# A change to a kernel

A Trainium2 kernel in raw Bass. Each change is traced through the code before it is run; then its result is given, and at the end why.

## The inputs

From the reference program:

~~~python
kernel_name = 'mk_recurrent_d1_jaxref_r4_ec451e'
_drawn_inputs = setup_inputs
def setup_inputs(seed: int=0):
    np.random.seed(seed)
    _w = jnp.asarray
    def _L0_attn_setup():
        import jax, jax.numpy as jnp
        import numpy as np
        B, S, D = (4, 512, 256)
        key = jax.random.key(seed)
        kx, kq, kk, kv = jax.random.split(key, 4)
        bound = float(np.sqrt(6.0 / (D + D)))
        return {'x': jax.random.normal(kx, (B, S, D), dtype=jnp.float32), 'WQ': jax.random.uniform(kq, (D, D), jnp.float32, -bound, bound), 'WK': jax.random.uniform(kk, (D, D), jnp.float32, -bound, bound), 'WV': jax.random.uniform(kv, (D, D), jnp.float32, -bound, bound)}
    _L0_attn_in = _L0_attn_setup()
    def _L0_ffn_setup():
        import jax, jax.numpy as jnp
        import numpy as np
        E = 8
        G = 4
        LG = 2
        TOPK = 2
        ROUTE_SCALE = 1.0
        def _grouped_mm(x, w, counts):
            counts = counts.astype(jnp.int32)
            if hasattr(jax.lax, 'ragged_dot'):
                return jax.lax.ragged_dot(x, w, counts)
            offs = jnp.cumsum(counts)
            eid = jnp.searchsorted(offs, jnp.arange(x.shape[0]), side='right')
            oh = jax.nn.one_hot(eid, w.shape[0], dtype=x.dtype)
            return jnp.einsum('nd,ne,edh->nh', x, oh, w)
        key = jax.random.key(seed)
        ks = jax.random.split(key, 8)
        bs, slen, dim, hid, shid = (2, 512, 256, 128, 256)
        std = 0.02
        return {'x': jax.random.normal(ks[0], (bs, slen, dim), jnp.float32), 'w_gate': jax.random.normal(ks[1], (E, dim), jnp.float32) * std, 'w1': jax.random.normal(ks[2], (E, dim, hid), jnp.float32) * std, 'w2': jax.random.normal(ks[3], (E, hid, dim), jnp.float32) * std, 'w3': jax.random.normal(ks[4], (E, dim, hid), jnp.float32) * std, 'sw1': jax.random.normal(ks[5], (shid, dim), jnp.float32) * std, 'sw2': jax.random.normal(ks[6], (dim, shid), jnp.float32) * std, 'sw3': jax.random.normal(ks[7], (shid, dim), jnp.float32) * std, 'expert_bias': jnp.zeros((E,), jnp.float32)}
    _L0_ffn_in = _L0_ffn_setup()
    _d = {'L0_attn_x': _L0_attn_in['x'], 'L0_attn_WQ': _L0_attn_in['WQ'], 'L0_attn_WK': _L0_attn_in['WK'], 'L0_attn_WV': _L0_attn_in['WV'], 'L0_ffn_w_gate': _L0_ffn_in['w_gate'], 'L0_ffn_w1': _L0_ffn_in['w1'], 'L0_ffn_w2': _L0_ffn_in['w2'], 'L0_ffn_w3': _L0_ffn_in['w3'], 'L0_ffn_sw1': _L0_ffn_in['sw1'], 'L0_ffn_sw2': _L0_ffn_in['sw2'], 'L0_ffn_sw3': _L0_ffn_in['sw3'], 'L0_ffn_expert_bias': _L0_ffn_in['expert_bias']}
    _x0 = _d['L0_attn_x']
    _d['L0_attn_x'] = jax.random.normal(jax.random.fold_in(jax.random.key(seed), 1), (8, 512, 256), dtype=_x0.dtype)
    del _x0
    return _d
def setup_inputs(seed=0):
    import zlib
    import numpy as np
    out = dict(_drawn_inputs(seed))
    spreads = {'L0_ffn_expert_bias': (0.0, 0.8)}
    factors = {'L0_attn_WQ': 8.0,
     'L0_attn_WK': 8.0,
     'L0_attn_WV': 8.0,
     'L0_ffn_w_gate': 8.0,
     'L0_ffn_w1': 8.0,
     'L0_ffn_w2': 8.0,
     'L0_ffn_w3': 8.0,
     'L0_ffn_sw1': 8.0,
     'L0_ffn_sw2': 8.0,
     'L0_ffn_sw3': 8.0}
    for name, (base, spread) in spreads.items():
        noise = np.random.default_rng([zlib.crc32(name.encode()), seed]).standard_normal(out[name].shape)
        drawn = base * np.exp(spread * noise) if base else spread * noise
        out[name] = jnp.asarray(drawn.astype(out[name].dtype))
    for name, factor in factors.items():
        out[name] = (out[name] * factor).astype(out[name].dtype)
    return out
~~~

## The kernel

This version passes the check below. Parts that the changes do not touch are left out, as marked.

~~~python
from contextlib import ExitStack
import concourse.bass as bass
import concourse.mybir as mybir
F32 = mybir.dt.float32
F32R = mybir.dt.float32r
BF16 = mybir.dt.bfloat16
ALU = mybir.AluOpType
ACT = mybir.ActivationFunctionType
AX = mybir.AxisListType
P = 128
EPS = 1e-5
MASKED = -3.0e38
DROPPED = 1.0e38
def build(nc, x, WQ, WK, WV, w_gate, w1, w2, w3, sw1, sw2, sw3, expert_bias, out):
    B, S, D = x.shape
# ... lines 16 to 28 left out
    with ExitStack() as ctx:
# ... lines 30 to 33 left out
        bank = [ctx.enter_context(nc.psum_tensor(f"bank{i}", [P, 512], F32)) for i in range(8)]
# ... lines 35 to 43 left out
        before = sb("before", [P, G, G])
# ... lines 45 to 63 left out
        x_ring = sb("x_ring", [P, 2, T, D])
# ... lines 65 to 79 left out
        qT = arena[:, XT + VV:XT + VV + QT].rearrange("p (h c s) -> p h c s", h=2, c=C)
        pT = arena[:, XT + VV + QT:].rearrange("p (r h s) -> p r h s", r=2, h=2)
        SW, HT, SS, OH, PO = 2 * 3 * C * D, 2 * C * S, 2 * RG * 2 * H, RG * P, 2 * RG * PAIRS
        assert SW + HT + SS + 2 * OH + PO + P <= XT + VV + QT + PT
        part_end = [0]
        def part(n):
            part_end[0] += n
            return arena[:, part_end[0] - n:part_end[0]]
        swT = part(SW).rearrange("p (h w c d) -> p h w c d", h=2, w=3, c=C)
        A_stack = part(P)
        assert part_end[0] <= XT + VV // 2
        hT = part(HT).rearrange("p (h c s) -> p h c s", h=2, c=C)
        silu_split = part(SS).rearrange("p (g r h d) -> p g r h d", g=2, r=RG, h=2)
        one_hot_T = part(2 * OH).rearrange("p (g s) -> p g s", g=2)
        pair_one_hot = part(PO).rearrange("p (g r s) -> p g r s", g=2, r=RG)
        A_T = sb("A_T", [P, P], F32R)
        B_T = sb("B_T", [P, PAIRS])
        xn8 = sb("xn8", [P, C, 8])
        w13_flat = w13[:, :, :, :, :].rearrange("p a e c h -> p (a e c h)")
        h_silu = w13_flat[:, 0:C * S].rearrange("p (c s) -> p c s", c=C)
        h_full = w13_flat[:, C * S:2 * C * S].rearrange("p (c s) -> p c s", c=C)
        gate = w13_flat[:, 2 * C * S:3 * C * S].rearrange("p (t d) -> p t d", t=T)
        row_silu = w13_flat[:, 3 * C * S:4 * C * S].rearrange("p (g r d) -> p g r d", g=2, r=RG)
        w_rows = sb("w_rows", [P, NR])
        pair_rows = sb("pair_rows", [P, NR], BF16)
        gs = sb("gs", [P, NT, G])
        l_max = sb("l_max", [P, NT])
        l_sum = sb("l_sum", [P, NT])
        l_inv = sb("l_inv", [P, NT])
        raw_flat = raw_qkv[:, :, :, :].rearrange("p n c d -> p (n c d)")
        RT = NT * E
        ra, rb, rc, rs = [raw_flat[:, n * RT:(n + 1) * RT].rearrange("p (t e) -> p t e", e=E) for n in range(4)]
        scratch_end = [4 * RT]
        def scratch(n):
            scratch_end[0] += n
            return raw_flat[:, scratch_end[0] - n:scratch_end[0]]
        beats = scratch(T * G * 2 * G).rearrange("p (t g u h) -> p t g u h", t=T, g=G, u=2)
        rank = scratch(T * G).rearrange("p (t g) -> p t g", t=T)
        left = scratch(T * E).rearrange("p (t e) -> p t e", t=T)
        best = scratch(T * E).rearrange("p (t e) -> p t e", t=T)
        picked = scratch(T * K * E).rearrange("p (t k e) -> p t k e", t=T, k=K)
        w_picked = scratch(T * K * E).rearrange("p (t k e) -> p t k e", t=T, k=K)
        largest = scratch(T)
        e_of = sb("e_of", [P, NT, K])
        at_least = sb("at_least", [P, NT, K, E], BF16)
        ends = sb("ends", [P, E])
        at_or_past = raw_flat[:, 0:NR * (E - 1)].rearrange("p (r e) -> p r e", e=E - 1)
        g_of = raw_flat[:, 2 * RT:2 * RT + NR]
        sum_w, pair_out = raw_flat[:, 0:H], raw_flat[:, H:H + PAIRS]
        names = """x0_half0 x0_half1 w_loaded x_loaded out_stored last_stored experts_loaded
            const_part const_ready wq_turned wq_ready wk_ready m_summed m_hi_ready m_ready wvg_hi wvg_ready gate_turned
            stats_part stats_done rstd_part rstd_done centered xn0_tiles xn_done x_turned x_hi x_lo xT_copied
            v_summed v_hi v_lo logits_kept q_summed q_hi q_lo scores_done max_done exp_done
# ... lines 133 to 141 stand in the diff
        block = ctx.enter_context(nc.Block())
        LOOP1 = B - 2
        LAST_PIECES = (slice(0, 2), slice(2, 3), slice(3, 4))
        WARM_UP = 18
        ROUTE = 20
        ROUTED = 2 + ROUTE * B
        def sequence(i):
            return 0 if isinstance(i, int) and i == B - 1 else i + 1
        @block.sync
        def _(sp):
            def load_x(b, slot_b):
                sp.dma_start(x_ring[:, slot_b % 2, :, :], x_v[b, :, :, :]).then_inc(s["x_loaded"], 16)
            for half in range(2):
                t2 = slice(2 * half, 2 * half + 2)
                sp.dma_start(x_ring[:, 0, t2, :], x_v[0, :, t2, :]).then_inc(s[f"x0_half{half}"], 16)
            for n, w in enumerate((WQ, WK)):
                sp.dma_start(raw_qkv[:, n, :, :], w.rearrange("(c p) k -> p c k", p=P)).then_inc(s["wqk_loaded"], 16)
            sp.dma_start(raw_qkv[:, 2, :, :], WV.rearrange("(c p) k -> p c k", p=P)).then_inc(s["w_loaded"], 16)
            sp.dma_start(raw_gate[:, :], w_gate).then_inc(s["w_loaded"], 16)
            sp.dma_start(bias_bc[:, :], expert_bias.unsqueeze(0).to_broadcast([P, E])).then_inc(s["bias_loaded"], 16)
            load_x(1, 1)
            def copy_xT(b):
                sp.wait_ge(s["x_lo"], C * (b + 1))
                for h, dst in enumerate((xT_hi_all, xT_lo_all)):
                    sp.dma_start(dst[:, b, :, :].bitcast(F32), xT[:, h, :, :].bitcast(F32)).then_inc(s["xT_copied"], 16)
            def step(b):
                sp.wait_ge(s["xn_done"], b + 1)
                sp.wait_ge(s["x_loaded"], 16 * b + 16)
                load_x(b + 2, b)
                copy_xT(b)
            step(0)
            for n, w in enumerate((sw1, sw3, sw2)):
                sp.dma_start(raw_sw[:, n, :, :], w.rearrange("(c p) k -> p c k", p=P)).then_inc(s["experts_loaded"], 16)
            for n, w in enumerate((w1, w3)):
                sp.dma_start(w13[:, n, :, :, :], w.rearrange("e (c p) h -> p e c h", p=P)).then_inc(s["experts_loaded"], 16)
            sp.dma_start(w2_sb[:, :, :], w2.rearrange("e h d -> h e d")).then_inc(s["experts_loaded"], 16)
            with sp.Fori(1, LOOP1) as b:
# ... lines 179 to 207 stand in the diff
            def made(ins):
                ins.then_inc(s["const_part"], 1)
            made(nc.gpsimd.memset(ident[:, :], 0.0))
            made(nc.gpsimd.memset(causal_bf[:, :], 0.0))
            made(nc.gpsimd.memset(before[:, :, :], 1.0))
            made(nc.gpsimd.memset(neg_half[:, :], -0.5))
            made(nc.gpsimd.memset(eps[:, :], EPS))
            made(nc.gpsimd.memset(zero_bf[:, :], 0.0))
            made(nc.gpsimd.memset(ones_bf[:, :], 1.0))
            pool.wait_ge(s["const_part"], 7)
            made(nc.gpsimd.affine_select(out=ident[:, :], in_=ident[:, :], compare_op=ALU.not_equal, fill=1.0, base=0,
                                         pattern=[[-1, P]], channel_multiplier=1))
            made(nc.gpsimd.affine_select(out=causal_bf[:, :], in_=causal_bf[:, :], compare_op=ALU.is_ge, fill=MASKED,
                                         base=0, pattern=[[-1, P]], channel_multiplier=1))
            made(nc.gpsimd.affine_select(out=before[:, :, :], in_=before[:, :, :], compare_op=ALU.is_ge, fill=0.0, base=-1,
                                         pattern=[[1, G], [-1, G]], channel_multiplier=0))
            pool.wait_ge(s["const_part"], 10)
            nc.gpsimd.tensor_copy(ident_bf[:, :], ident[:, :]).then_inc(s["const_ready"], 1)
            def rstd_of(b):
                pool.wait_ge(s["stats_done"], b + 1)
                nc.gpsimd.tensor_tensor(var_eps[:, :], mv[:, :, 1], eps[:, :], ALU.add).then_inc(s["rstd_part"], 1)
                pool.wait_ge(s["rstd_part"], b + 1)
                if not isinstance(b, int) or b > 0:
                    pool.wait_ge(s["xn_done"], b)
                nc.gpsimd.tensor_tensor(rstd[:, :], var_eps[:, :], neg_half[:, :], ALU.pow).then_inc(s["rstd_done"], 1)
            def normalise(n, half):
                t2 = slice(2 * half, 2 * half + 2)
                if half == 0:
                    pool.wait_ge(s["x_turned"], C * n)
                nc.gpsimd.tensor_tensor(xn[:, t2, :], x_ring[:, n % 2, t2, :], mv[:, t2, 0:1].to_broadcast([P, 2, D]),
                                        ALU.subtract).then_inc(s["centered"], 1)
                pool.wait_ge(s["centered"], 2 * n - 3 + half)
                ins = nc.gpsimd.tensor_tensor(xn[:, t2, :], xn[:, t2, :], rstd[:, t2].unsqueeze(2).to_broadcast([P, 2, D]),
                                              ALU.mult)
                if half == 1:
                    ins.then_inc(s["xn_done"], 1)
            def iota(dst, pattern, base, mult):
                nc.gpsimd.iota(dst, pattern=pattern, base=base, channel_multiplier=mult,
                               allow_small_or_imprecise_dtypes=True).then_inc(s["const_ready"], 1)
            rstd_of(0)
            iota(iota_e[:, :], [[1, E]], 0, 0)
            iota(iota_em[:, :], [[1, E]], -8, 0)
            iota(iota_pair[:, :], [[1, PAIRS]], -8, 0)
            iota(row_id[:, :, :], [[K * P, NT], [1, K]], 0, K)
            iota(partition[:, :], [[0, 1]], -8, 1)
            def keep_logits(b):
                pool.wait_ge(s["v_lo"], T * (b + 1))
                nc.gpsimd.tensor_tensor(logits[:, bass.ds(b * T, T), :], v_ring[:, b % 2, 0, :, D:VG].bitcast(F32),
                                        v_ring[:, b % 2, 1, :, D:VG].bitcast(F32), ALU.add).then_inc(s["logits_kept"], 1)
            def shift_logits(b):
                tiles = bass.ds(b * T, T)
                pool.wait_ge(s["logits_max"], b + 1)
                nc.gpsimd.tensor_tensor(ra[:, tiles, :], logits[:, tiles, :], l_max[:, tiles].unsqueeze(2).to_broadcast([P, T, E]),
                                        ALU.subtract).then_inc(s["shifted"], 1)
            def score(b):
                tiles = bass.ds(b * T, T)
                pool.wait_ge(s["inv_sum"], b + 1)
                nc.gpsimd.tensor_tensor(rc[:, tiles, :], rb[:, tiles, :], l_inv[:, tiles].unsqueeze(2).to_broadcast([P, T, E]),
                                        ALU.mult).then_inc(s["scored"], 1)
                pool.wait_ge(s["scored"], 3 * b + 1)
                nc.gpsimd.tensor_tensor(rs[:, tiles, :], rc[:, tiles, :], bias_bc[:, :].unsqueeze(1).to_broadcast([P, T, E]),
                                        ALU.add).then_inc(s["scored"], 1)
                pool.wait_ge(s["scored"], 3 * b + 2)
                both = rs[:, tiles, :].rearrange("p t (g u) -> p t g u", u=2)
                nc.gpsimd.tensor_tensor(gs[:, tiles, :], both[:, :, :, 0], both[:, :, :, 1], ALU.add).then_inc(s["scored"], 1)
            rstd_of(1)
            keep_logits(0)
            pool.wait_ge(s["bias_loaded"], 16)
            with pool.Fori(0, LOOP1) as b:
                shift_logits(b)
                rstd_of(b + 2)
                normalise(b + 2, 0)
                normalise(b + 2, 1)
                score(b)
                keep_logits(b + 1)
            shift_logits(B - 2)
            score(B - 2)
            keep_logits(B - 1)
# ... lines 286 to 301 stand in the diff
                return nc.tensor.matmul(dst, lhsT, rhs, start=start, stop=stop, skip_group_check=True, **kw)
            def split_products(dst, terms, onto=False):
                last = len(terms) - 1
                for n, (lh, ll, rh, rl) in enumerate(terms):
                    mm(dst, lh, rh, n == 0 and not onto, False)
                    mm(dst, lh, rl, False, False)
                    ins = mm(dst, ll, rh, False, n == last)
                return ins
            pe.wait_ge(s["const_part"], 7)
            for _ in range(WARM_UP):
                mm(bank[7][:, 0:D], zero_bf[:, 0:P], zero_bf[:, :], True, True)
            pe.wait_ge(s["const_ready"], 1)
            pe.wait_ge(s["wqk_loaded"], 16 * 2)
            for n in range(2):
                for kc in range(C):
                    for dc in range(C):
                        ins = nc.tensor.transpose(bank[n][:, kc * D + dc * P:kc * D + (dc + 1) * P],
                                                  raw_qkv[:, n, dc, kc * P:(kc + 1) * P], ident[:, :])
                ins.then_inc(s["wq_turned"], 1)
            pe.wait_ge(s["w_loaded"], 16 * 2)
            for dc in range(C):
                ins = nc.tensor.transpose(bank[2][:, dc * E:(dc + 1) * E], raw_gate[:, dc * P:(dc + 1) * P], ident[0:E, 0:E])
            ins.then_inc(s["gate_turned"], 1)
            sc_bank, pt_bank, pv_bank, v_bank, x_bank = bank[0:2], bank[2:4], bank[4], bank[5], bank[6:8]
            first_v_banks = [bank[5], bank[4], bank[2], bank[3]]
            def turn_x0():
                for t in range(T):
                    if t < T - 1:
                        pe.wait_ge(s["xn0_tiles"], t + 1)
                    else:
                        pe.wait_ge(s["xn_done"], 1)
                    for c in range(C):
                        ins = nc.tensor.transpose(x_bank[c][:, t * P:(t + 1) * P], xn[:, t, c * P:(c + 1) * P], ident[:, :])
                        if t == T - 1:
                            ins.then_inc(s["x_turned"], 1)
            def turn_x(b, c):
                pe.wait_ge(s["xn_done"], b + 1)
                if not isinstance(b, int) or b > 0:
                    pe.wait_ge(s["q_lo"], C * b)
                for t in range(T):
                    ins = nc.tensor.transpose(x_bank[c][:, t * P:(t + 1) * P], xn[:, t, c * P:(c + 1) * P], ident[:, :])
                ins.then_inc(s["x_turned"], 1)
            def values(b, t):
                tok = slice(t * P, (t + 1) * P)
                dst = v_bank
                if isinstance(b, int) and b == 0:
                    dst = first_v_banks[t]
# ... lines 349 to 359 left out
            def scores(b, i):
# ... lines 361 to 363 left out
                if i >= 2 or not isinstance(b, int) or b > 0:
# ... lines 365 to 371 left out
            def turn_probs(b, i):
                pe.wait_ge(s["exp_done"], T * b + i + 1)
                if i >= 2 or not isinstance(b, int) or b > 0:
# ... lines 375 to 378 left out
            def weigh(b, i):
                pe.wait_ge(s["pT_lo"], T * b + i + 1)
                if i > 0 or not isinstance(b, int) or b > 0:
# ... lines 382 to 424 left out
            with pe.Fori(1, LOOP1) as b:
# ... lines 426 to 429 left out
            def turn_sw(n):
                if n == 0:
                    pe.wait_ge(s["experts_loaded"], 16 * 6)
# ... lines 433 to 466 left out
            h1_bank, h3_bank, o_bank, bc_bank, g_bank, acc_bank = bank[0:2], bank[2:4], bank[4], bank[5], bank[6], bank[7]
            def hidden(i, hc, w, dst, done):
                b = sequence(i)
                if not isinstance(i, int) or i > 0:
                    pe.wait_ge(s["h_mult_done"], C * i + hc - (C - 1))
# ... lines 472 to 474 left out
            def routed_out():
                mm(o_bank[:, 0:D], zero_bf[:, 0:P], zero_bf[:, :], True, False)
                pe.wait_ge(s["pairs_ready"], 1)
                for g in range(E):
                    mm(o_bank[0:8, 0:D], pair_out[:, g * 8:(g + 1) * 8], w2_sb[:, g, :], False, False)
# ... lines 480 to 483 left out
            def shared_out(i, half):
                if half == 0:
                    pe.wait_ge(s["h_lo"], C * (i + 1))
                if half == 1 or not isinstance(i, int) or 0 < i < B - 1:
                    pe.wait_ge(s["gate_done"], 2 * i + half)
                for u in range(2):
                    ins = out_tile(2 * half + u, o_bank[:, u * D:(u + 1) * D], onto=isinstance(i, int) and i == B - 1 and u == 0)
                ins.then_inc(s["o_done"], 1)
            def spread_pairs(i, g):
                if g == 1 or not isinstance(i, int) or i > 0:
# ... lines 494 to 498 left out
            def gather(i, g):
                pe.wait_ge(s["one_hot_done"], 2 * i + g + 1)
                if g == 1 or not isinstance(i, int) or i > 0:
# ... lines 502 to 517 left out
            hidden(0, 0, 0, h1_bank, "h1_done")
# ... lines 519 to 525 left out
            hidden(0, 0, 1, h3_bank, "h3_done")
# ... lines 527 to 529 left out
            hidden(0, 1, 0, h1_bank, "h1_done")
# ... lines 531 to 534 left out
            hidden(0, 1, 1, h3_bank, "h3_done")
# ... lines 536 to 539 left out
            def step2(i):
                hidden(i, 0, 0, h1_bank, "h1_done")
                hidden(i, 0, 1, h3_bank, "h3_done")
                spread_pairs(i, 0)
                shared_out(i - 1, 0)
                accumulate(i - 1, 0)
                gather(i, 0)
                spread_pairs(i, 1)
                hidden(i, 1, 0, h1_bank, "h1_done")
                shared_out(i - 1, 1)
                gather(i, 1)
                hidden(i, 1, 1, h3_bank, "h3_done")
                accumulate(i - 1, 1)
            with pe.Fori(1, B - 1) as i:
                step2(i)
# ... lines 555 to 557 left out
            hidden(i, 0, 0, h1_bank, "h1_done")
            hidden(i, 0, 1, h3_bank, "h3_done")
# ... lines 560 to 564 left out
            hidden(i, 1, 0, h1_bank, "h1_done")
            hidden(i, 1, 1, h3_bank, "h3_done")
# ... lines 567 to 569 left out
            pe.wait_ge(s["sum_ready"], 1)
            nc.tensor.transpose(bc_bank[:, 0:PAIRS], sum_w[0:PAIRS, :], ident[0:PAIRS, 0:PAIRS]).then_inc(s["sum_turned"], 1)
            pe.wait_ge(s["gate_done"], 2 * i)
# ... lines 573 to 575 left out
            for t, dst in ((2, g_bank), (3, bc_bank)):
                out_tile(t, dst[:, 0:D]).then_inc(s["last_tile_done"], 1)
        @block.scalar
        def _(act):
# ... lines 580 to 583 left out
            def x_high(b, c):
                if not isinstance(b, int) or b > 0:
# ... lines 586 to 590 left out
            def v_high(b, t):
                src = first_v_banks[t] if isinstance(b, int) and b == 0 else v_bank
                act.wait_ge(s["v_summed"], T * b + t + 1)
                copy(v_ring[:, b % 2, 0, t, :], src[:, 0:VG]).then_inc(s["v_hi"], 1)
            def q_high(b, c):
                act.wait_ge(s["q_summed"], C * b + c + 1)
                if c == 0 and (not isinstance(b, int) or b > 0):
                    act.wait_ge(s["scores_done"], T * b)
                copy(qT[:, 0, c, :], x_bank[c][:, :]).then_inc(s["q_hi"], 1)
            def soft(b, i):
                act.wait_ge(s["max_done"], T * b + i + 1)
                if i >= 2 or not isinstance(b, int) or b > 0:
                    act.wait_ge(s["p_turned"], T * b + i - 1)
                if not isinstance(b, int) or b > 0:
# ... lines 605 to 608 left out
            def p_high(b, i):
                act.wait_ge(s["p_turned"], T * b + i + 1)
                if i >= 2 or not isinstance(b, int) or b > 0:
# ... lines 612 to 622 left out
            act.wait_ge(s["w_loaded"], 16 * 2)
# ... lines 624 to 664 left out
            with act.Fori(1, LOOP1) as b:
# ... lines 666 to 675 left out
            soft(b, 1)
            exp_logits(b)
            p_high(b, 0)
            sw_high(0)
            soft(b, 2)
            p_high(b, 1)
            sw_high(1)
            soft(b, 3)
            keep_attn(b, 0)
            p_high(b, 2)
            sw_high(2)
            p_high(b, 3)
            keep_attn(b, 1)
            keep_attn(b, 2)
            act.wait_ge(s["tables_summed"], 4)
            copy(A_T[:, 0:PAIRS], x_bank[0][:, 0:PAIRS]).then_inc(s["a_split"], 1)
            keep_attn(b, 3)
            act.wait_ge(s["a_turned"], 1)
            copy(A_stack, x_bank[0][:, 0:P]).then_inc(s["a_ready"], 1)
            h1_bank, h3_bank, o_bank, bc_bank, g_bank, acc_bank = bank[0:2], bank[2:4], bank[4], bank[5], bank[6], bank[7]
            def silu_hidden(i, hc):
                act.wait_ge(s["h1_done"], C * i + hc + 1)
                if not isinstance(i, int) or i > 0:
                    act.wait_ge(s["h_mult_done"], C * i + hc - (C - 1))
                nc.scalar.activation(h_silu[:, hc, :], h1_bank[hc][:, :], ACT.Silu).then_inc(s["h_silu_done"], 1)
            def h_high(i, hc):
                act.wait_ge(s["h_mult_done"], C * i + hc + 1)
                if not isinstance(i, int) or i > 0:
                    act.wait_ge(s["o_done"], 2 * i)
                copy(hT[:, 0, hc, :], h_full[:, hc, :]).then_inc(s["h_hi"], 1)
            def silu_rows(i, g):
                act.wait_ge(s["route"], ROUTED)
                act.wait_ge(s["gathered"], 2 * i + g + 1)
                if not isinstance(i, int) or i > 0:
                    act.wait_ge(s["rows_lo"], 2 * i + g - 1)
                for j in range(RG):
                    r = g * RG + j
                    nc.scalar.activation(row_silu[:, g, j, :], g_bank[:, j * H:(j + 1) * H], ACT.Silu,
                                         scale=w_rows[:, bass.ds(i * RB + r, 1)]).then_inc(s["rows_silu"], 1)
            def rows_high(i, g):
                act.wait_ge(s["rows_silu"], RB * i + RG * (g + 1))
                if not isinstance(i, int) or i > 0:
                    act.wait_ge(s[f"accumulated{g}"], i)
                for j in range(RG):
                    weight = w_rows[:, :].rearrange("p (t k) -> p t k", k=K)[:, bass.ds(i * T + (g * RG + j) // K, 1), j % K]
                    ins = copy(silu_split[:, g, j, 0, :], row_silu[:, g, j, :], scale=weight)
# ... lines 722 to 730 stand in the diff
            silu_rows(0, 0)
            silu_hidden(0, 1)
            rows_high(0, 0)
            silu_rows(0, 1)
            h_high(0, 1)
            rows_high(0, 1)
            def step2(i):
                silu_hidden(i, 0)
                silu_out(i - 1, 0)
                silu_rows(i, 0)
                rows_high(i, 0)
                silu_hidden(i, 1)
                silu_rows(i, 1)
                silu_out(i - 1, 1)
# ... lines 745 to 751 stand in the diff
            silu_rows(i, 0)
            rows_high(i, 0)
            silu_rows(i, 1)
            silu_out(i - 1, 0)
            rows_high(i, 1)
            silu_hidden(i, 1)
            silu_out(i - 1, 1)
            h_high(i, 0)
            h_high(i, 1)
            silu_out(i, 0)
            for t, src in ((2, g_bank), (3, bc_bank)):
                act.wait_ge(s["last_tile_done"], t - 1)
                nc.scalar.activation(gate[:, t, :], src[:, 0:D], ACT.Silu).then_inc(s["last_gate_done"], 1)
        @block.vector
        def _(dve):
            sc_bank, pt_bank, pv_bank, v_bank, x_bank = bank[0:2], bank[2:4], bank[4], bank[5], bank[6:8]
            first_v_banks = [bank[5], bank[4], bank[2], bank[3]]
            def low(dst, src, high):
                return nc.vector.tensor_tensor(dst, src, high.bitcast(F32), ALU.subtract)
            def stats(b, t):
                if isinstance(b, int) and b == 0:
                    dve.wait_ge(s[f"x0_half{t // 2}"], 16)
                elif t == 0:
                    dve.wait_ge(s["x_loaded"], 16 * (b + 1) - 16)
                if t == T - 1 and (not isinstance(b, int) or b > 2):
                    dve.wait_ge(s["centered"], 2 * b - 4)
                ins = nc.vector.bn_stats(bn[:, t, :], x_ring[:, b % 2, t, :])
                if t == T - 1:
                    ins.then_inc(s["stats_part"], 1)
            def mean_var(b):
                dve.wait_ge(s["const_ready"], 1)
                dve.wait_ge(s["stats_part"], b + 1)
                if not isinstance(b, int) or b > 0:
                    dve.wait_ge(s["rstd_part"], b)
                for t in range(T):
                    ins = nc.vector.bn_aggr(mv[:, t, :], bn[:, t, :])
                ins.then_inc(s["stats_done"], 1)
            def scale_x(b, t):
                if t == 0:
                    dve.wait_ge(s["rstd_done"], b + 1)
                    if b > 0:
                        dve.wait_ge(s["x_turned"], C * b)
                ins = nc.vector.tensor_scalar(xn[:, t, :], x_ring[:, b, t, :], mv[:, t, 0:1], rstd[:, t:t + 1],
                                              ALU.subtract, ALU.mult)
                if t == T - 1:
                    ins.then_inc(s["xn_done"], 1)
                elif b == 0:
# ... lines 799 to 802 left out
            def v_low(b, t):
                src = first_v_banks[t] if isinstance(b, int) and b == 0 else v_bank
# ... lines 805 to 817 left out
            def invert(b, i):
                dve.wait_ge(s["exp_done"], T * b + i + 1)
                if not isinstance(b, int) or b > 0:
# ... lines 821 to 826 left out
            def logits_sum(b):
                dve.wait_ge(s["route_exp"], b + 1)
                tiles = bass.ds(b * T, T)
                nc.vector.tensor_reduce(l_sum[:, tiles], rb[:, tiles, :], AX.X, ALU.add).then_inc(s["inv_part"], 1)
            def logits_inv(b):
                dve.wait_ge(s["inv_part"], b + 1)
                tiles = bass.ds(b * T, T)
                nc.vector.reciprocal(l_inv[:, tiles], l_sum[:, tiles]).then_inc(s["inv_sum"], 1)
            def route(b, k):
# ... lines 836 to 844 left out
                elif k == 2:
                    ins = nc.vector.tensor_tensor(beats[:, :, :, 1, :], beats[:, :, :, 1, :],
                                                  before[:, :, :].unsqueeze(1).to_broadcast([P, T, G, G]), ALU.mult)
                elif k == 3:
                    ins = nc.vector.tensor_reduce(rank, beats.rearrange("p t g u h -> p t g (u h)"), AX.X, ALU.add)
                elif k == 4:
                    ins = nc.vector.tensor_scalar(rank, rank, 2.0, -DROPPED, ALU.is_ge, ALU.mult)
                elif k == 5:
                    ins = nc.vector.tensor_tensor(left.rearrange("p t (g u) -> p t g u", u=2), scores.rearrange("p t (g u) -> p t g u", u=2),
                                                  rank.unsqueeze(3).to_broadcast([P, T, G, 2]), ALU.add)
                elif k in (6, 12):
                    ins = nc.vector.tensor_reduce(largest, left, AX.X, ALU.max)
                elif k in (7, 13):
                    ins = nc.vector.tensor_tensor(best, left, largest.unsqueeze(2).to_broadcast([P, T, E]), ALU.is_equal)
                elif k in (8, 14):
                    ins = nc.vector.scalar_tensor_tensor(out=best, in0=best, scalar=-8.0, in1=iota_e[:, :].unsqueeze(1).to_broadcast([P, T, E]),
                                                         op0=ALU.mult, op1=ALU.add)
                elif k in (9, 15):
                    ins = nc.vector.tensor_reduce(e_of[:, tiles, expert], best, AX.X, ALU.min)
                elif k in (10, 16):
                    ins = nc.vector.tensor_tensor(picked[:, :, expert, :], iota_em[:, :].unsqueeze(1).to_broadcast([P, T, E]),
                                                  e_of[:, tiles, expert:expert + 1].to_broadcast([P, T, E]), ALU.is_equal)
                elif k == 11:
                    ins = nc.vector.scalar_tensor_tensor(out=left, in0=picked[:, :, 0, :], scalar=-DROPPED, in1=left, op0=ALU.mult, op1=ALU.add)
                elif k == 17:
                    ins = nc.vector.tensor_tensor(w_picked, picked, rc[:, tiles, :].unsqueeze(2).to_broadcast([P, T, K, E]), ALU.mult)
                elif k == 18:
                    ins = nc.vector.tensor_reduce(w_rows[:, bass.ds(b * RB, RB)].rearrange("p (t k) -> p t k", k=K), w_picked, AX.X, ALU.add)
                elif k == 19:
# ... lines 874 to 890 left out
            nc.vector.tensor_tensor(pair_of_partition[:, :], partition[:, :], upper[:, :], ALU.add).then_inc(s["route"], 1)
# ... lines 892 to 912 left out
            def step(b, norm=True):
                p = b + 1
                n = b + 2
                routes = not isinstance(b, int) or b > 0
# ... lines 917 to 972 left out
            with dve.Fori(1, LOOP1) as b:
# ... lines 974 to 989 left out
            nc.vector.tensor_tensor(xn8[:, :, :], xT_hi_all[:, 0, :, 0:8].bitcast(F32), xT_lo_all[:, 0, :, 0:8].bitcast(F32),
                                    ALU.add).then_inc(s["xn8_ready"], 1)
# ... lines 992 to 1023 left out
            low(A_T[:, PAIRS:P], x_bank[0][:, 0:PAIRS], A_T[:, 0:PAIRS]).then_inc(s["a_split"], 1)
            for k in range(5, ROUTE):
                route(b, k)
            dve.wait_ge(s["counted"], 1)
            nc.vector.tensor_reduce(ends[:, :], bank[5][:, 0:P].rearrange("p (r e) -> p e r", e=E), AX.X, ALU.add
                                    ).then_inc(s["route"], 1)
            dve.wait_ge(s["route"], ROUTED + 1)
            nc.vector.tensor_tensor(at_or_past, row_id[:, :, :].rearrange("p t k -> p (t k)").unsqueeze(2).to_broadcast([P, NR, E - 1]),
                                    ends[:, 0:E - 1].unsqueeze(1).to_broadcast([P, NR, E - 1]), ALU.is_ge).then_inc(s["route"], 1)
            dve.wait_ge(s["route"], ROUTED + 2)
            nc.vector.tensor_reduce(g_of, at_or_past, AX.X, ALU.add).then_inc(s["route"], 1)
            dve.wait_ge(s["route"], ROUTED + 3)
            nc.vector.scalar_tensor_tensor(out=pair_rows[:, :], in0=g_of, scalar=float(E),
                                           in1=e_of[:, :, :].rearrange("p t k -> p (t k)"),
                                           op0=ALU.mult, op1=ALU.add).then_inc(s["rows_ready"], 1)
            h1_bank, h3_bank, o_bank, bc_bank, g_bank, acc_bank = bank[0:2], bank[2:4], bank[4], bank[5], bank[6], bank[7]
            def pair_one_hots(i, g):
                if not isinstance(i, int) or i > 0:
                    dve.wait_ge(s[f"accumulated{g}"], i)
                elif g == 0:
                    dve.wait_ge(s["rows_ready"], 1)
                nc.vector.tensor_tensor(pair_one_hot[:, g, :, :], iota_pair[:, :].unsqueeze(1).to_broadcast([P, RG, PAIRS]),
                                        pair_rows[:, bass.ds(i * RB + g * RG, RG)].unsqueeze(2).to_broadcast([P, RG, PAIRS]),
                                        ALU.is_equal).then_inc(s["pair_one_hot_done"], 1)
            def one_hot(i, g):
                dve.wait_ge(s["bc_done"], 2 * i + g + 1)
                if not isinstance(i, int) or i > 0:
                    dve.wait_ge(s["gathered"], 2 * i + g - 1)
                nc.vector.tensor_scalar(one_hot_T[:, g, :], bc_bank[:, :], pair_of_partition[:, 0:1], None,
                                        ALU.is_equal).then_inc(s["one_hot_done"], 1)
            def h_mult(i, hc):
                dve.wait_ge(s["h_silu_done"], C * i + hc + 1)
                dve.wait_ge(s["h3_done"], C * i + hc + 1)
                if not isinstance(i, int) or i > 0:
                    dve.wait_ge(s["h_lo"], C * i + hc + 1 - C)
                nc.vector.tensor_tensor(h_full[:, hc, :], h3_bank[hc][:, :], h_silu[:, hc, :], ALU.mult).then_inc(s["h_mult_done"], 1)
            def h_low(i, hc):
                dve.wait_ge(s["h_hi"], C * i + hc + 1)
                low(hT[:, 1, hc, :], h_full[:, hc, :], hT[:, 0, hc, :]).then_inc(s["h_lo"], 1)
            def rows_low(i, g):
                dve.wait_ge(s["rows_hi"], 2 * i + g + 1)
                for j in range(RG):
                    ins = nc.vector.scalar_tensor_tensor(out=silu_split[:, g, j, 1, :], in0=row_silu[:, g, j, :],
                                                         scalar=w_rows[:, bass.ds(i * RB + g * RG + j, 1)],
                                                         in1=silu_split[:, g, j, 0, :].bitcast(F32),
                                                         op0=ALU.mult, op1=ALU.subtract)
                ins.then_inc(s["rows_lo"], 1)
# ... lines 1071 to 1077 stand in the diff
            one_hot(0, 0)
            one_hot(0, 1)
            h_low(0, 0)
            dve.wait_ge(s["tables_summed"], 8)
            nc.vector.tensor_copy(B_T[:, :], bank[7][:, 0:PAIRS]).then_inc(s["b_kept"], 1)
            h_mult(0, 1)
            rows_low(0, 0)
            h_low(0, 1)
            pair_one_hots(0, 1)
            def step2(i):
                one_hot(i, 0)
                rows_low(i - 1, 1)
                gate_attn(i - 1, 0).then_inc(s["gated"], 1)
                one_hot(i, 1)
                h_mult(i, 0)
                pair_one_hots(i, 0)
                rows_low(i, 0)
                h_mult(i, 1)
                gate_attn(i - 1, 1).then_inc(s["gated"], 1)
                h_low(i, 0)
                pair_one_hots(i, 1)
                h_low(i, 1)
            with dve.Fori(1, B - 1) as i:
                step2(i)
            i = B - 1
            one_hot(i, 0)
            pair_one_hots(i, 0)
            rows_low(i - 1, 1)
            one_hot(i, 1)
            h_mult(i, 0)
            pair_one_hots(i, 1)
            rows_low(i, 0)
            gate_attn(i - 1, 0).then_inc(s["gated"], 1)
            rows_low(i, 1)
            h_mult(i, 1)
            dve.wait_ge(s["accumulated0"], B)
            dve.wait_ge(s["accumulated1"], B)
            nc.vector.tensor_reduce(sum_w[0:PAIRS, :], acc_bank[0:PAIRS, 0:2 * H].rearrange("p (h d) -> p d h", h=2),
                                    AX.X, ALU.add).then_inc(s["sum_ready"], 1)
            dve.wait_ge(s["sum_turned"], 1)
            nc.vector.tensor_tensor(pair_out, bc_bank[:, 0:PAIRS], B_T[:, :], ALU.mult).then_inc(s["pairs_ready"], 1)
# ... lines 1119 to 1125 stand in the diff
                    dve.wait_ge(s["gate_done"], 2 * i + 1)
                else:
                    dve.wait_ge(s["last_gate_done"], n)
                nc.vector.tensor_tensor(gate[:, tiles, :], gate[:, tiles, :], attn_all[:, tiles, :], ALU.mult).then_inc(s["last_gated"], 1)
            def plus_x(n):
                tiles = LAST_PIECES[n]
                slot = x_ring[:, i % 2, tiles, :]
                dve.wait_ge(s["last_gated"], n + 1)
                nc.vector.tensor_tensor(slot, slot, gate[:, tiles, :], ALU.add).then_inc(s["last_summed"], 1)
            times_attn(0)
            times_attn(1)
            plus_x(1)
            times_attn(2)
            plus_x(2)
NAMES = ["L0_attn_x", "L0_attn_WQ", "L0_attn_WK", "L0_attn_WV", "L0_ffn_w_gate", "L0_ffn_w1", "L0_ffn_w2", "L0_ffn_w3",
         "L0_ffn_sw1", "L0_ffn_sw2", "L0_ffn_sw3", "L0_ffn_expert_bias"]
def kernel(**inputs):
    import numpy as np
    import concourse.bacc as bacc
    from concourse.bass_utils import run_bass_kernel_spmd
    nc = bacc.Bacc("TRN2", target_bir_lowering=False, num_devices=1)
    arrays, args = {}, []
    for name in NAMES:
        a = np.ascontiguousarray(inputs[name])
        arrays[f"in_{name}"] = a
        args.append(nc.dram_tensor(f"in_{name}", a.shape, mybir.dt.from_np(a.dtype), kind="ExternalInput").ap())
    out = nc.dram_tensor("out", inputs["L0_attn_x"].shape, F32, kind="ExternalOutput").ap()
    build(nc, *args, out)
    r = run_bass_kernel_spmd(nc, [arrays], core_ids=[0])
    return r.results[0]["out"]
~~~

## The check

Each version is built for the chip and then run in the instruction-level simulator with its race detector on. The run must end, and the outputs must be finite and agree with the reference within bounds. A version can fail by a data race, a semaphore race, a deadlock, NaN or inf, wrong values, a read of memory that it has not written, or a refusal by the build. The simulator fills memory that was never written with NaN and refuses most reads of bytes that still belong to an earlier tile. The race detector takes semaphore waits and drains, with what follows from them, as order. Queue order serves between TensorE's matmuls and transposes, except in the row-tile case below; on another engine it does not order a compute instruction's write after an earlier compute instruction's read, whatever the distance. It also counts as data races, when nothing orders them, two engines on one PSUM bank and 32-partition quadrant, reads included; two matmuls from different row tiles of one tiling mode into one bank and quadrant; and two Pool instructions in which different Q7 cores both read or both write the same 16 partitions, the cores being counted from each operand's start partition. A wait on an engine's compute instruction covers its earlier compute instructions. Most reads of SBUF or PSUM bytes last written under another tensor's name are refused, padding included.

## Change 1, to the kernel above

~~~diff
--- before.py
+++ after.py
@@ -133,9 +133,9 @@
             p_turned pT_hi pT_lo pv_done inv_done attn_kept
             sw_turned sw_hi sw_ready xn8_ready tables_summed b_kept a_split a_turned a_ready
             route logits_max shifted route_exp inv_sum scored counted rows_ready
-            h1_done h3_done h_silu_done h_mult_done h_hi h_lo o_done gate_done gated summed
+            h1_done h3_done h_silu_done h_mult_done h_hi h_lo o_done gate_done gated summed0 summed1
             bc_done one_hot_done gathered rows_silu rows_hi rows_lo pair_one_hot_done accumulated0 accumulated1
-            inv_part wqk_loaded sum_ready sum_turned pairs_ready last_tile_done last_gate_done last_gated last_summed bias_loaded""".split()
+            inv_part wqk_loaded sum_ready sum_turned pairs_ready last_tile_done last_gate_done last_gated last_added last_summed bias_loaded""".split()
         s = {n: sem(n) for n in names}
         x_v = x.rearrange("b (t p) d -> b p t d", p=P)
         out_v = out.rearrange("b (t p) d -> b p t d", p=P)
@@ -179,29 +179,22 @@
                 step(b)
             copy_xT(B - 2)
             copy_xT(B - 1)
-            def reload_x(i):
-                sp.wait_ge(s["x_loaded"], 16 * (B + i - 1))
-                load_x(sequence(i), i)
-            sp.wait_ge(s["xn_done"], B)
-            reload_x(0)
-            reload_x(1)
             def store(i):
-                sp.wait_ge(s["summed"], i + 1)
+                sp.wait_ge(s[f"summed{i % 2}"], 16 * (i // 2 + 1))
                 sp.dma_start(out_v[sequence(i), :, :, :], x_ring[:, i % 2, :, :]).then_inc(s["out_stored"], 16)
-                sp.wait_ge(s["out_stored"], 16 * (i + 1))
-            with sp.Fori(0, B - 3) as i:
+            for i in range(B - 2):
                 store(i)
-                reload_x(i + 2)
-            store(B - 3)
-            reload_x(B - 1)
+            sp.wait_ge(s["out_stored"], 16 * (B - 2))
+            load_x(sequence(B - 1), B - 1)
             store(B - 2)
             for n in (1, 0, 2):
                 tiles = LAST_PIECES[n]
                 if n == 0:
-                    sp.wait_ge(s["summed"], B)
+                    sp.wait_ge(s["last_added"], 1)
                 else:
                     sp.wait_ge(s["last_summed"], n)
                 sp.dma_start(out_v[0, :, tiles, :], x_ring[:, (B - 1) % 2, tiles, :]).then_inc(s["last_stored"], 16)
+            sp.wait_ge(s["out_stored"], 16 * (B - 1))
             sp.wait_ge(s["last_stored"], 16 * len(LAST_PIECES))
         @block.gpsimd
         def _(pool):
@@ -286,16 +279,14 @@
             shift_logits(B - 1)
             score(B - 1)
             def add_x(i):
-                pool.wait_ge(s["x_loaded"], 16 * (B + i))
                 pool.wait_ge(s["gated"], 2 * (i + 1))
-                slot = x_ring[:, i % 2, :, :]
-                nc.gpsimd.tensor_tensor(slot, slot, gate[:, :, :], ALU.add).then_inc(s["summed"], 1)
-            with pool.Fori(0, B - 1) as i:
+                pool.dma_start(x_ring[:, i % 2, :, :], x_v[sequence(i), :, :, :], accum_op=ALU.add).then_inc(s[f"summed{i % 2}"], 16)
+            for i in range(B - 1):
                 add_x(i)
-            pool.wait_ge(s["x_loaded"], 16 * (2 * B - 1))
+            pool.wait_ge(s["x_loaded"], 16 * B)
             pool.wait_ge(s["last_gated"], 1)
             slot = x_ring[:, (B - 1) % 2, LAST_PIECES[0], :]
-            nc.gpsimd.tensor_tensor(slot, slot, gate[:, LAST_PIECES[0], :], ALU.add).then_inc(s["summed"], 1)
+            nc.gpsimd.tensor_tensor(slot, slot, gate[:, LAST_PIECES[0], :], ALU.add).then_inc(s["last_added"], 1)
         @block.tensor
         def _(pe):
             def mm(dst, lhsT, rhs, start, stop, **kw):
@@ -722,9 +713,12 @@
                 ins.then_inc(s["rows_hi"], 1)
             def silu_out(i, half):
                 act.wait_ge(s["o_done"], 2 * i + half + 1)
-                if not isinstance(i, int) or i > 0:
-                    act.wait_ge(s["summed"], i)
-                nc.scalar.activation(gate[:, 2 * half:2 * half + 2, :].rearrange("p t d -> p (t d)"), o_bank[:, :],
+                if isinstance(i, int) and i < 2:
+                    act.wait_ge(s["xn_done"], B - 1 + i)
+                elif not isinstance(i, int) or i < B - 1:
+                    act.wait_ge(s["out_stored"], 16 * (i - 1))
+                to = gate if isinstance(i, int) and i == B - 1 else x_ring[:, i % 2, :, :]
+                nc.scalar.activation(to[:, 2 * half:2 * half + 2, :].rearrange("p t d -> p (t d)"), o_bank[:, :],
                                      ACT.Silu).then_inc(s["gate_done"], 1)
             silu_hidden(0, 0)
             h_high(0, 0)
@@ -745,7 +739,9 @@
                 h_high(i, 0)
                 h_high(i, 1)
                 rows_high(i, 1)
-            with act.Fori(1, B - 1) as i:
+            step2(1)
+            step2(2)
+            with act.Fori(3, B - 1) as i:
                 step2(i)
             i = B - 1
             silu_hidden(i, 0)
@@ -1071,7 +1067,7 @@
             def gate_attn(i, half):
                 dve.wait_ge(s["gate_done"], 2 * i + half + 1)
                 b = sequence(i)
-                g2 = gate[:, 2 * half:2 * half + 2, :]
+                g2 = x_ring[:, i % 2, 2 * half:2 * half + 2, :]
                 return nc.vector.tensor_tensor(g2, g2, attn_all[:, bass.ds(b * T + 2 * half, 2), :], ALU.mult)
             pair_one_hots(0, 0)
             h_mult(0, 0)
@@ -1119,7 +1115,7 @@
             gate_attn(i - 1, 1).then_inc(s["gated"], 1)
             h_low(i, 0)
             h_low(i, 1)
-            dve.wait_ge(s["x_loaded"], 16 * (2 * B - 1))
+            dve.wait_ge(s["x_loaded"], 16 * B)
             def times_attn(n):
                 tiles = LAST_PIECES[n]
                 if n == 0:
~~~

### Trace

1. Hunks in order.
 - Names: `summed` becomes `summed0`, `summed1`; `last_added` is new.
 - sync: all reloads except one are gone. `store(i)` waits on the parity semaphore and no longer waits on `out_stored` after its DMA.
 - gpsimd: `add_x` becomes an accumulating DMA from DRAM into `x_ring[:, i % 2]`, incrementing `summed0/1` by 16. The last piece increments `last_added`.
 - scalar `silu_out`: writes into `x_ring` for i < 7, `gate` for i = 7; waits on `xn_done` or `out_stored`. Steps 1 and 2 are peeled, and the loop becomes Fori(3, 7).
 - vector `gate_attn`: works in place on `x_ring`.
 - vector tail: waits `x_loaded` 16 * B.

2. Count of `x_loaded`, B = 8. `load_x(1, 1)` gives 16. `step(0)` and Fori(1, 6) give six more, reaching 112. The remaining `load_x(sequence(B - 1), B - 1)` loads batch 0 into slot 1 and gives 128 = 16 * B. Both consumers wait for 128. Before it is issued, `sp.wait_ge(s["out_stored"], 16 * (B - 2))` asks for 96, the full sum of stores 0 to 5, so slot 1 is free of store 5. This closes.

3. First writes to the ring by ACT. Is slot 0 free at `silu_out(0, 0)`? Its last phase-one reader is the normalisation of batch 6. `xn_done` counts one per batch, so `xn_done >= B - 1 + 0 = 7` covers batch 6, with its subtract and, through `stats_done` and `rstd_done`, its bn_stats. For `silu_out(1, 0)` the wait is 8, which covers batch 7 in slot 1. The DMA loads of these slots preceded those reads. No cycle arises, since `xn_done` does not depend on phase two. This closes.

4. The add. `gated` reaches 2(i+1) after both halves of `gate_attn(i, ...)`, each of which waits `gate_done >= 2i + half + 1`. Then the Pool queue issues the accumulating DMA. The Trainium skill's DMA page allows accumulation on GpSimd (SWDGE) only, and this is that queue. Source and destination are both float32 with shape [128, 4, 256], and the destination names each element once. The batch is `sequence(i)` = i + 1, matching the `attn_all` slice and the store.

5. Can the two accumulating DMAs in flight confuse `summed`? `add_x(0)` and `add_x(1)` increment different semaphores. `add_x(2)` returns to `summed0`, but it needs `gated >= 6`, hence `silu_out(2)`, hence its wait on `out_stored`. `store(0)` itself had waited `summed0 >= 16`. The parity split separates adjacent adds, provided that the `out_stored` wait really means store 0 finished. That condition is taken next.

6. `out_stored`. Increments: `sp.dma_start(out_v[sequence(i), ...], x_ring[:, i % 2, ...]).then_inc(s["out_stored"], 16)`. Waits on ACT: `act.wait_ge(s["out_stored"], 16 * (i - 1))`. By hand:
 - `silu_out(2, 0)`, called from trip i = 3, waits 16 and overwrites slot 0. Store 0 must be complete.
 - `silu_out(3, 0)` waits 32, meant for stores 0 and 1; slot 1.
 - `silu_out(5, 0)` waits 64.
 - `silu_out(6, 0)`, with int i = 6, waits 80, meant for stores 0 to 4; slot 0.
 The numbers are correct if stores finish one after another.

7. Question: may store 1 be in flight before store 0 has completed? Between the two, sync does only `sp.wait_ge(s["summed1"], 16)`. That value comes from `add_x(1)`, which needs `gated >= 4`, which needs `gate_attn(1, 1)`, which needs `gate_done >= 4` from `silu_out(1, 1)`. `silu_out(1, ...)` waits on `xn_done >= 8`, not on `out_stored`. No link of this chain contains the completion of store 0. The removed line `sp.wait_ge(s["out_stored"], 16 * (i + 1))` was the one that held store 1 back.

8. Could the ACT wait of 16 be placed before store 1 by something else? `silu_out(2, 0)` comes after `silu_out(1, 1)` in ACT order, and after `silu_out(1, 1)` the DVE, Pool DMA and sync chain runs independently of ACT. Nothing makes sync wait for ACT to pass its wait before issuing store 1. So the 16 increments of store 0 and the 16 of store 1 are both able to feed `out_stored` while ACT waits for 16.

9. Does the shared sync queue order them? The Trainium skill's DMA page says completion is not FIFO per issuing engine, and that two DMAs in flight on one semaphore let a wait for the first pass on early engine completions of the second. A value of 16 may be, for example, 10 from store 0 and 6 from store 1. ACT would then write `x_ring` slot 0 while store 0 still reads it.

10. The same shape recurs. Store 2 follows a wait that was meant for store 0, but store 1 may still be open beside it; `silu_out(3, 0)` waits 32 with stores 0, 1 and possibly 2 contributing. `silu_out(6, 0)` waits 80 with store 5 possibly contributing. The waits of 96 and 112 on sync ask for every store issued so far, so those two are exact.

11. Contrast with the phase-one loads: `step(b)` has `sp.wait_ge(s["x_loaded"], 16 * b + 16)` before each `load_x`, which keeps one load in flight per semaphore. The stores no longer have such a line.

12. Remaining places. The last piece: `store(6)` reads slot 0, the tail writes slot 1, disjoint. `gate` is written for i = 7 only, by ACT, and read after `gate_done >= 2 * i + 1` or `last_gate_done`. `last_added` is incremented once and waited for 1. No unwritten byte is read: `x_ring` is filled by `silu_out` before `gate_attn`. The ACT and DVE operands are float32 SBUF at partition 0, legal. No deadlock: store 0 needs only add 0, so the `out_stored` wait of `silu_out(2)` is always reached eventually.

13. Weighing. The first fault met is the wait for 16 in `silu_out(2, 0)`, which increments of store 0 or store 1 can meet. The missing order follows from the printed lines on every schedule. The data race on slot 0 is its consequence; values may well come out right in a simulated timing. The forecast is a semaphore race on `out_stored`; the remaining doubt is whether the detector takes stores of one queue as ordered.

Verdict before the run: it fails with a semaphore race (chance of passing: 10 in 100).

### Result

The version failed with a semaphore race.

~~~text
SemaphoreRace: SP (I-124) increments semaphore 104:out_stored from 16 to 32 and is not ordered after Activation (I-3232)'s wait for it >= 16, which can be met by SP (I-122) (incremented it to 16) and also by this update: on hardware the wait may pass after either.
~~~

## Trying a fix

Steps 7 to 9 found it: SP I-122 is store 0, I-124 store 1, and Activation I-3232 the wait for 16 in `silu_out(2, 0)`. A repair can order each store after the previous store's increments; one wait inside the loop also cures step 10's later cases.

~~~diff
--- before.py
+++ after.py
@@ -185,5 +185,5 @@
             for i in range(B - 2):
                 store(i)
-            sp.wait_ge(s["out_stored"], 16 * (B - 2))
+                sp.wait_ge(s["out_stored"], 16 * (i + 1))
             load_x(sequence(B - 1), B - 1)
             store(B - 2)
~~~

Each store from 1 to 6 now follows the full count of its predecessors, so no ACT wait of 16 to 80 can be met by a later store. The loop's last wait is still 96, which guards the reload of slot 1. No deadlock arises: store i completes without anything later. The remaining risk is a hidden fault around the accumulating DMAs, but their parity semaphores are ordered through the same stores. Chance of passing: 88 in 100.

The patched version passed the check.

The pass confirms the repair: each store from 1 to 6 is issued once all earlier stores have completed, and the last loop wait still asks for 96. The patched version was not run on a chip. The patch gives more order than the buffers need, since neighbouring stores read different ring slots: it gives up the overlap of two stores. The accumulating DMAs and the writes into `x_ring` stay.

## Why change 1 failed

An increment that a wait did not count is safe if it comes after the wait, or after the increments that the wait counted. Store 1's came after neither. That the sync queue gives no such order is the Trainium skill's DMA page's rule. Before the change, `sp.wait_ge(s["out_stored"], 16 * (i + 1))` supplied it.

By that page a chip could be harmed too: ACT might overwrite slot 0 while store 0 still reads it (not run).

The trace in hindsight. The forecast was right. Step 7 decided it by following store 1's only wait back to `silu_out(1, 1)` and finding no completion of store 0 on the way; step 9 supplied the rule. Recounted: loads give 16 + 96 = 112, then 128; the ACT waits are 16, 32, 48, 64 and 80 at i = 2 to 6; the sync waits are 96 and 112.

Step 12 has two false details, neither of which bears on the verdict. ACT's input in `silu_out` is `o_bank`, a PSUM bank, so not all ACT operands are in SBUF. `gate` is also written by DVE, which multiplies it in place in `times_attn`. The count of `xn_done` in step 3 takes in the `scale_x` calls for batches 0 and 1, which are not among the printed lines; the deciding steps 7 to 9 rest on printed ones. Step 3 also names `rstd_done`, but no Pool line waits for it: at batch 6 the link is the wait on `stats_done` in `rstd_of` and Pool's order after that wait.

The result settles the doubt in step 13: the checker does not take the increments of two stores on the sync queue as ordered. The further overlaps in step 10, at i = 3 and i = 6, are the same fault, and the wait inside the store loop removes them in the patched version.

To carry over. Where several DMAs increment one semaphore, as here once the completion wait after each was dropped, check for every wait below the final total whether a later DMA can be issued before that wait has passed and before the DMAs that it counts have completed. If it can, early completions of the later DMA may meet the wait.
